# A change to a kernel

A Trainium2 kernel in raw Bass. Each change is traced through the code before it is run; then its result is given, and at the end why.

## The inputs

The reference program's inputs, by name, type and shape:

~~~text
x: float32 [64, 32, 256]
cond_2048: float32 [64, 256]
L0_cond_ada_w: float32 [256, 1536]
L0_cond_ada_b: float32 [1536]
L0_cond_qkv_w: float32 [256, 6144]
L0_cond_qkv_b: float32 [6144]
L0_cond_out_w: float32 [2048, 256]
L0_cond_out_b: float32 [256]
L0_cond_ffn_w1: float32 [256, 1024]
L0_cond_ffn_b1: float32 [1024]
L0_cond_ffn_w2: float32 [1024, 256]
L0_cond_ffn_b2: float32 [256]
L1_cond_W_ih: float32 [256, 768]
L1_cond_W_hh: float32 [256, 768]
L1_cond_b_ih: float32 [768]
L1_cond_b_hh: float32 [768]
L2_cond_rms_weight: float32 [256]
L2_cond_Wk: float32 [256, 256]
L2_cond_Wo: float32 [256, 256]
L2_cond_ln_gamma: float32 [256]
L2_cond_ln_beta: float32 [256]
L3_cond_coupling: float32 [256, 256]
L3_cond_bias: float32 [256]
~~~

## The kernel

This version passes the check below. Parts that the changes do not touch are left out, as marked.

~~~python
import numpy as np
import concourse.bass as bass
from concourse import mybir
F32 = mybir.dt.float32
F32R = mybir.dt.float32r
BF16 = mybir.dt.bfloat16
ACT = mybir.ActivationFunctionType
ALU = mybir.AluOpType
AX = mybir.AxisListType
P = 128
B, T, D = 64, 32, 256
KC = D // P
TOK = B * T
NG = 4
GT = TOK // NG
GB = B // NG
NT = GT // P
BT = P // T
HEADS, DH = 16, 128
NU = 4
HU = HEADS // NU
INNER = HEADS * DH
MLP = 4 * D
MC = MLP // P
NBLK, BLK = 8, T // 8
DT, EPSILON, ALPHA, BETA, CLAMP = 0.01, 0.08, 0.7, 0.8, 20.0
LN_EPS = 1e-6
WARM_GRU, WARM_START = 10, 12
C_ = DT / 2
A_ = EPSILON * C_
SHIFT = ALPHA / BETA
K2 = 1 - A_ * BETA
K3 = 1 - A_ * BETA * K2
K4 = 1 - 2 * A_ * BETA * K3
K5 = 1 - (A_ * BETA / 3) * (1 + 2 * K2 + 2 * K3 + K4)
W1 = (A_ * C_ / 3) * (1 - BETA * (2 * A_ - 2 * A_ ** 2 * BETA + 2 * A_ ** 3 * BETA ** 2))
W2 = (A_ * C_ / 3) * (2 - BETA * (2 * A_ - 2 * A_ ** 2 * BETA))
W3 = (A_ * C_ / 3) * (2 - 2 * A_ * BETA)
W4 = A_ * C_ / 3
Q_IN_Z3, Q_IN_Z4, Q2_IN_Z4 = 1 + 2 * A_ ** 2 * BETA * C_, 1 + 2 * A_ ** 3 * BETA ** 2 * C_, 1 + 2 * A_ ** 2 * BETA * C_
assert np.float32(Q_IN_Z3) == np.float32(Q_IN_Z4) == np.float32(Q2_IN_Z4) == np.float32(1)
VEC = {}
_at = 0
for _name, _n in (("ada_b", 12), ("qkv_b", 48), ("out_b", 2), ("ffn_b1", 8), ("ffn_b2", 2), ("b_ih", 6),
                  ("b_hh", 6), ("rms_w", 2), ("ln_gamma", 2), ("ln_beta", 2), ("l3_bias", 2)):
    VEC[_name] = _at
    _at += _n
NVEC = _at
SHIFT1, SCALE1, GATE1, SHIFT2, SCALE2, GATE2 = range(6)
ADA_FIRST = 4
IDLE_LOAD, IDLE_FIRST = 40, 16
SOFT = ("max", "sub", "sum", "recip", "norm", "tr0", "tr1", "tr2", "tr3")
GATE = ("gate0", "add0", "gate1", "add1")
FIRST_GATES = (0, 1, 2, 4, 3, 5)
LN2_MOD = ("norm", "scale0", "scale1", "shift0", "shift1")
SUMS1 = NG - 2
LAG = 2
GRU_PE = ("r0", "r1", "z0", "hn0", "z1", "hn1")
GRU_DVE = ("pre_r0", "pre_r1", "pre_z0", "r_hn0", "pre_n0", "z_h0", "pre_z1", "zc_n0", "r_hn1", "h0", "pre_n1",
           "z_h1", "zc_n1", "h1")
GRU_ACT = ("r0", "z0", "zc0", "n0", "r1", "zc1", "z1", "n1")
# ... lines 62 to 71 stand in the diff
            "mul0", "att0", "att1", "recip", "awo")
POOL_PE = ("score06", "rms06", "score7", "rms7", "blocks0", "blocks1", "sum")
POOL_ACT = ("copy0", "square0", "copy1", "square1", "ln06", "inv06", "sq06", "square7", "ln7", "inv7", "sq7", "exp", "blocks1")
RK_FIRST = ("V3", "V4", "sq1", "V5", "D1a", "D1b")
LOG_EXP, EXP_TANH = "natural_log_exp_and_others", "exp_and_others"
OLD = NBLK - 1
RK_START = 3
RK_ACT_START = 2 - 5
def at(step, events, name):
    return step * len(events) + events.index(name) + 1
def rk_pool_count(step, name):
    return 1 + at(step, RK_POOL, name) - (1 if step >= 0 else 0)
def build(nc, xT, cond, ada_w, qkv_w, out_w, ffn_w1, ffn_w2, w_ih, w_hh, wk, wo, coup, vecs, out):
    from contextlib import ExitStack
    ctx = ExitStack()
    base = (nc.sbuf_base + 127) // 128 * 128
    end = nc.sbuf_usable_end
    KB = 1024
    def place(name, shape, dtype, offset):
        size = (int(np.prod(shape[1:])) * (2 if dtype == BF16 else 4) + 31) // 32 * 32
        assert offset + size <= end, (name, offset + size, end)
        return nc.alloc_sbuf_tensor_at(name, shape, dtype, offset=offset), offset + size
    def row(at_, *tiles):
        made = []
        for name, shape, dtype in tiles:
            t, at_ = place(name, shape, dtype, at_)
            made.append(t)
        return (*made, at_)
    with ctx:
        x_all, ada, vec, cnd, ones, eps_t, gb, idle, ones_r, perm = row(
            base, ("x_all", [P, KC, TOK], F32), ("ada", [P, 12, B], F32), ("vec", [P, NVEC], F32),
            ("cnd", [P, KC, B], F32), ("ones", [P, P], F32),
            ("eps_t", [P, 8], F32), ("gb", [P, 8], F32), ("idle", [P, P], BF16), ("ones_r", [P, P], F32R))
        W_hi, W_lo, a_w = row(perm, ("W_hi", [P, NU, KC, 3, HU * DH], F32R), ("W_lo", [P, NU, KC, 3, HU * DH], F32R))
        (wo_hi, wo_lo, stage, rs, x_hi0, x_lo0, x_hi1, x_lo1, qk, V, Pr, BD, o_hi, o_lo, mx, sm, a_end) = row(
            a_w, ("wo_hi", [P, HEADS, D], F32R), ("wo_lo", [P, HEADS, D], F32R), ("stage", [P, 3, HU * DH], F32),
            ("rs", [P, GT], F32),
            ("x_hi0", [P, KC, GT], F32R), ("x_lo0", [P, KC, GT], F32R),
            ("x_hi1", [P, KC, GT], F32R), ("x_lo1", [P, KC, GT], F32R),
            ("qk", [P, 2, 2, GT], F32), ("V", [P, NT, HU * DH], F32), ("Pr", [P, NT * HU, T], F32),
            ("BD", [P, NT * HU, P], F32), ("o_hi", [P, 2, GT], F32R), ("o_lo", [P, 2, GT], F32R),
            ("mx", [P, NT * HU], F32), ("sm", [P, NT * HU], F32))
        x_off = a_w + 32 * KB + 6 * KB + 2 * KB
        sq0, xc0, sq1, xc1, x_end = row(x_off, ("sq0", [P, KC, GT], F32), ("xc0", [P, KC, GT], F32),
                                        ("sq1", [P, KC, GT], F32), ("xc1", [P, KC, GT], F32))
        x_hi, x_lo, xc, sq = (x_hi0, x_hi1), (x_lo0, x_lo1), (xc0, xc1), (sq0, sq1)
        q_off = perm + 2 * 48 * KB + 32 * KB + 6 * KB + 4 * KB * 2 + 2 * KB + 8 * KB
        early, early_end = place("early", [P, 3, HU * DH], F32, x_off + 8 * KB)
        assert early_end <= x_end
        ada_sb, _ = place("ada_sb", [P, KC, 6 * D], F32, q_off)
        (f1_raw, f2_raw, f1_hi, f1_lo, g_hi, f2_hi, f2_lo, m_hi0, m_lo0, g_lo, m_hi1, m_lo1, f_w) = row(
            perm, ("f1_raw", [P, KC, MLP], F32), ("f2_raw", [P, MC, D], F32),
            ("f1_hi", [P, KC, MLP], F32R), ("f1_lo", [P, KC, MLP], F32R), ("g_hi", [P, MC, GT], F32R),
            ("f2_hi", [P, MC, D], F32R), ("f2_lo", [P, MC, D], F32R),
            ("m_hi0", [P, KC, GT], F32R), ("m_lo0", [P, KC, GT], F32R), ("g_lo", [P, MC, GT], F32R),
            ("m_hi1", [P, KC, GT], F32R), ("m_lo1", [P, KC, GT], F32R))
        m_hi, m_lo = (m_hi0, m_hi1), (m_lo0, m_lo1)
        assert f_w <= a_w
        (xtb, xtb_end) = row(a_w, ("xtb", [P, KC, T + 1, B], F32))
        (xorig, fc, fsq, frs, gel, ysc, ih_raw, hh, ih_hi, ih_lo, wk_sb, wo_sb, cp, blk, blk_part, f_end) = row(
            xtb_end, ("xorig", [P, KC, TOK], F32), ("fc", [P, KC, GT], F32),
            ("fsq", [P, KC, GT], F32), ("frs", [P, GT], F32), ("gel", [P, 2, GT], F32), ("ysc", [P, KC, GT], F32),
            ("ih_raw", [P, KC, 3 * D], F32), ("hh", [P, KC, 3 * D], F32),
            ("ih_hi", [P, KC, 3 * D], F32R), ("ih_lo", [P, KC, 3 * D], F32R),
            ("wk_sb", [P, KC, D], F32), ("wo_sb", [P, KC, D], F32), ("cp", [P, KC, D], F32),
# ... lines 137 to 148 left out
        (wqr, wo_c, wo_m, s_mx, s_rs, att, awo_sb, blk_old, s_end) = row(
            perm + 80 * KB, ("wqr", [P, KC, P], F32), ("wo_c", [P, KC, D], F32), ("wo_m", [P, KC], F32), ("s_mx", [P, 2, B], F32),
# ... lines 151 to 153 left out
        RKN = ("q", "qraw", "q2", "q3", "q4", "w", "w4", "Z2", "Z3", "Z4", "E1", "U3", "U4", "V3", "V4", "m", "b4", "P", "D0", "D1", "D2", "th0", "th1")
        rk = {}
        off = xtb_end
        for n in RKN:
            rk[n], off = place("rk_" + n, [P, KC, B], F32, off)
        cpc, ident, db, off = row(off, ("cpc", [P, KC, D], F32), ("ident", [P, P], F32), ("db", [P, 8], F32))
        assert off <= xtb_end + 24 * KB
        ps = ctx.enter_context(nc.psum_tensor("ps", [P, 8, 512], F32))
        PJ = (0, 1)
        SB = 2
        OB = (3, 4)
        YB = (5, 6)
        TB = 7
# ... lines 167 to 170 left out
        RK_PSUM = (("t3", 0, 0), ("U2", 0, 1), ("s1", 0, 2), ("s2", 0, 3),
                   ("s3", 0, 2), ("s4", 0, 3), ("qsq", 1, 0), ("V5", 6, 0))
        for n, bank, slot in RK_PSUM:
            rk[n] = ps[:, bank, KC * B * slot:KC * B * (slot + 1)].rearrange("p (c b) -> p c b", b=B)
        RK_BANK = ((SB, OB[0]), (OB[1], YB[0]))
        R_BANK, Z_BANK, N_BANK = (SB, OB[0]), (OB[1], YB[0]), (YB[1], TB)
        BLK_OUT = (TB, SB)
        MEAN_BANK, VAR_BANK = (*PJ, *PJ), (OB[0], TB, *PJ)
# ... lines 179 to 207 left out
        rk_pe, rk_act, rk_dve, rk_pool, rk0, db_done, id_ones, id_done, stored = (sem(n) for n in (
            "rk_pe", "rk_act", "rk_dve", "rk_pool", "rk0", "db_done", "id_ones", "id_done", "stored"))
        rk_th0, rk_first = sem("rk_th0"), sem("rk_first")
# ... lines 211 to 213 left out
        def ada_rows(which, g, c=None):
            lo = 2 * which
            bs = bass.ds(g * GB, GB) if not isinstance(g, int) else slice(g * GB, g * GB + GB)
            if c is not None:
                return ada[:, lo + c, bs].unsqueeze(2).to_broadcast([P, GB, T])
            return ada[:, lo:lo + 2, bs].unsqueeze(3).to_broadcast([P, KC, GB, T])
# ... lines 220 to 230 left out
        def batch_part(tile, c, lo, hi):
            return tile[:, c, 0:GT].rearrange("p (t b) -> p t b", b=B)[:, :, lo:hi]
# ... lines 233 to 244 left out
        def _(sp):
            def flat(tile):
                return tile[:, :, :].rearrange("p a b -> p (a b)")
            first = ADA_FIRST * P
            sp.dma_start(x_all[:, :, 0:GT], xT[:, :, 0:GT]).then_inc(ld_x0, 16)
            sp.dma_start(cnd[:, :, :], cond).then_inc(ld_v, 16)
            sp.dma_start(ada_sb[:, :, 0:first], ada_w[:, :, 0:first]).then_inc(ld_ada, 16)
# ... lines 252 to 254 left out
            sp.dma_start(ada_sb[:, :, first:], ada_w[:, :, first:]).then_inc(ld_ada2, 16)
# ... lines 256 to 258 left out
            for u in range(1, NU + 1):
# ... lines 260 to 268 left out
                sp.dma_start(stage[:, 0:2, :].rearrange("p a b -> p (a b)"),
                             out_w[:, HU * (u - 1) * D:HU * u * D]).then_inc(ld_stage, 16)
# ... lines 271 to 284 left out
            for i, (lo, hi) in enumerate(((0, 8), (8, 16), (16, 24), (24, T - 1))):
                sp.wait_ge(rk_pool, rk_pool_count(hi, "store"))
                sp.dma_start(out[:, :, lo:hi, :], xtb[:, :, lo:hi, :]).then_inc(stored, 16)
# ... lines 288 to 291 left out
        def _(pe):
            start_counts(pe, "pe")
            def three(out_, pairs, first=True, last=True):
                n = 3 * len(pairs)
                i = 0
                for lh, ll, rh, rl in pairs:
                    for lhsT, rhs in ((lh, rh), (ll, rh), (lh, rl)):
                        r = pe.matmul(out_, lhsT, rhs, start=first and i == 0, stop=last and i == n - 1)
                        i += 1
                return r
            def stat(src, s):
                for c in range(KC):
                    r = pe.matmul(ps[:, TB, :], ones[:, :], src[c], start=c == 0, stop=c == KC - 1)
                r.then_inc(s, 1)
            def stat_of_sum(src, s):
                pe.wait_ge(ones_done, 1)
                pe.matmul(ps[:, TB, :], ones_r[:, :], src[:, 1, :], start=True, stop=False)
                pe.matmul(ps[:, TB, :], ones_r[:, :], src[:, 0, :], start=False, stop=True).then_inc(s, 1)
# ... lines 310 to 334 left out
            def proj(n, ng, u, piece):
# ... lines 336 to 354 left out
                else:
                    t, hs = "qk".index(kind), slice(i * DH, i * DH + DH)
                    tiles = [(W_hi[:, u, c, t, hs], W_lo[:, u, c, t, hs], xh[:, c, :], xl[:, c, :]) for c in range(KC)]
                    if n == 0 and p == 0:
                        three(o, tiles[0:1], last=False)
                        pe.wait_ge(x1_lo, 1)
                        r = three(o, tiles[1:], first=False)
# ... lines 362 to 385 left out
            def head_sum(U, u, h, g):
# ... lines 387 to 392 left out
                for c in range(KC):
                    cs = slice(c * P, c * P + P)
                    r = three(ps[:, YB[c], :], [(wo_hi[:, k, cs], wo_lo[:, k, cs], o_hi[:, h % 2, :], o_lo[:, h % 2, :])],
                              first=k == 0, last=k == HEADS - 1)
                r.then_inc(out_done, 1)
            def ada_tiles(lo, hi, home):
                for j in range(lo, hi):
# ... lines 400 to 470 left out
            def down(k):
# ... lines 472 to 482 left out
                for c in range(KC):
                    cs = slice(c * P, c * P + P)
                    r = three(ps[:, ACC[g][c], :], [(f2_hi[:, m, cs], f2_lo[:, m, cs], g_hi[:, m, :], g_lo[:, m, :])],
                              first=m == 0, last=m == MC - 1)
# ... lines 487 to 490 left out
            def norm_sum(u, g, last):
                if last:
# ... lines 493 to 511 left out
            def keep_warm(n, bank=TB):
                for _ in range(n):
                    pe.matmul(ps[:, bank, 0:P], idle[:, :], idle[:, :], start=True, stop=True)
            def input_gates(j, lo, hi):
                for i in range(lo, hi):
# ... lines 517 to 534 left out
            def state_tile(t, part, c, k, bank, twice=True):
                ms = slice((KC * part + c) * P, (KC * part + c) * P + P)
                h_ = ht[:, t % 2, k, :]
                if twice:
# ... lines 539 to 593 left out
                state_tile(t, 0, 1, 1, R_BANK, False).then_inc(gru_pe, 1)
                state_tile(t, 1, 0, 1, Z_BANK).then_inc(gru_pe, 1)
                state_tile(t, 2, 0, 1, N_BANK, False).then_inc(gru_pe, 1)
                state_tile(t, 1, 1, 0, Z_BANK)
                state_tile(t, 1, 1, 1, Z_BANK).then_inc(gru_pe, 1)
                state_tile(t, 2, 1, 0, N_BANK)
                state_tile(t, 2, 1, 1, N_BANK, False).then_inc(gru_pe, 1)
                if t == 0:
                    pe.wait_ge(iw_lo, 1)
                    input_gates(0, 0, 36)
                j, s_ = t // 8, t % 8
                if j < NG - 1:
                    input_gates(j + 1, GI_STEPS[s_ - 1] if s_ else 0, GI_STEPS[s_])
                else:
                    pool_ahead(t)
            pe.wait_ge(h0, 1)
            pe.wait_ge(gel_done, 2 * MC * NG)
            for t in range(T):
                recur(t)
            def keys7_mm():
                pe.wait_ge(blk7, 1)
                for c in range(KC):
                    for k in range(KC):
                        r = pe.matmul(ps[:, SB, c * B:c * B + B], wk_sb[:, k, c * P:c * P + P], blk[:, k, OLD, :],
                                      start=k == 0, stop=k == KC - 1)
                r.then_inc(p_keys, 1)
            def score7():
                pe.wait_ge(p_dve, at(0, POOL_DVE, "copy7"))
                for k in range(KC):
                    r = pe.matmul(ps[:, OB[1], 0:B], wqr[:, k, :], keys[:, k, OLD * B:], start=k == 0, stop=k == KC - 1)
                r.then_inc(p_pe, 1)
            def rms7():
                pe.wait_ge(p_act, at(0, POOL_ACT, "square7"))
                for k in range(KC):
                    r = pe.matmul(ps[:, OB[0], 0:B], ones[:, :], keys2[:, k, OLD * B:], start=k == 0, stop=k == KC - 1)
                r.then_inc(p_pe, 1)
            def blocks_out(c, k):
                r = pe.matmul(ps[:, BLK_OUT[c], :], wo_c[:, k, c * P:c * P + P],
                              blk[:, k, :, :].rearrange("p n b -> p (n b)"), start=k == 0, stop=k == KC - 1)
                if k == KC - 1:
                    r.then_inc(p_pe, 1)
            def weight_sum():
                pe.wait_ge(id_done, 1)
                pe.wait_ge(p_act, at(0, POOL_ACT, "exp"))
                pe.wait_ge(p_dve, at(0, POOL_DVE, "scaled7"))
                for n in range(NBLK):
                    r = pe.matmul(ps[:, OB[0], 0:B], ident[:, :], s_at[:, n, :], start=n == 0, stop=n == NBLK - 1)
                r.then_inc(p_pe, 1)
            def variance(j):
                rows = yt2[:, :, 8 * j:8 * j + 8, :]
                if j in (1, 2):
                    pe.wait_ge(p_pair, j)
                    pe.matmul(ps[:, VAR_BANK[j], :], ones[:, :], rows[:, 0].rearrange("p t b -> p (t b)"), start=True,
                              stop=True).then_inc(p_var, 1)
                    return
                pe.wait_ge(p_sq, j + 1)
                for c in range(KC):
                    r = pe.matmul(ps[:, VAR_BANK[j], :], ones[:, :], rows[:, c].rearrange("p t b -> p (t b)"),
                                  start=c == 0, stop=c == KC - 1)
                r.then_inc(p_var, 1)
            def twice(ap):
                return ap.unsqueeze(1).to_broadcast([P, 2, B])
# ... lines 656 to 668 stand in the diff
                tanh_done(t, k, "b")
# ... lines 670 to 675 stand in the diff
                coupled(k, 1, 0, False, False)
# ... lines 677 to 682 stand in the diff
            rms7()
            blocks_out(0, 1)
            blocks_out(1, 0)
            blocks_out(1, 1)
            pe.wait_ge(rk_th0, KC)
            pe.wait_ge(p_dve, at(0, POOL_DVE, "scaled7"))
            for c in range(KC):
                coupled(1, c, 0, True, False)
                coupled(1, c, 1, False, False)
            weight_sum()
            mean_mm(2)
            mean_mm(3)
            for j in range(4):
                variance(j)
# ... lines 697 to 720 stand in the diff
            def ln_square(g):
                act.wait_ge(ln_dve, 2 * g + 1)
                act.activation(sq[g % 2][:, :, :], xc[g % 2][:, :, :], ACT.Square).then_inc(ln_act, 1)
            def ln_sqrt(g):
                act.wait_ge(ln_pe, 2 * g + 2)
                if g == 1:
                    act.wait_ge(x1_lo, 1)
                if g > 1:
                    act.wait_ge(ln_pool, 3 * (g - 1))
                act.activation(rs[:, :], ps[:, TB if g else OB[1], :], ACT.Sqrt, bias=eps_t[:, 0:1]).then_inc(ln_act, 1)
            def high(g):
                act.wait_ge(ln_pool, 3 * g)
                act.activation(x_hi[g % 2][:, :, :], xc[g % 2][:, :, :], ACT.Copy).then_inc(x1_hi, 1)
            def query(n, u, h):
                act.wait_ge(proj_done, 12 * n + 2 * h + 1)
                if h >= 2 or n:
                    act.wait_ge(scores_done, 4 * n + h - 1)
                else:
                    act.wait_ge(ada_mm, 2)
                act.activation(qk[:, 0, h % 2, :], ps[:, PJ[0], :], ACT.Identity,
                               bias=col("qkv_b", HU * u + h)).then_inc(act_evac, 1)
            def value(n, i):
                act.wait_ge(proj_done, 12 * n + 8 + i + 1)
                if n:
                    act.wait_ge(pv_done, 1 + 4 * n)
                act.activation(V[:, i, :], ps[:, PJ[0], :], ACT.Copy).then_inc(act_evac, 1)
            def exp(U):
                act.wait_ge(soft, len(SOFT) * U + 2)
                act.activation(Pr[:, :, :], Pr[:, :, :], ACT.Exp, scale=DH ** -0.5).then_inc(exp_done, 1)
            def out_high(U, u, h):
                act.wait_ge(pv_done, 1 + 4 * U + h + 1)
                act.wait_ge(out_done, 1 + 4 * U + max(h - 1, 0))
                act.activation(o_hi[:, h % 2, :], ps[:, OB[h % 2], :], ACT.Identity,
                               bias=col("qkv_b", 2 * HEADS + HU * u + h)).then_inc(ohi_done, 1)
            act.preload_act_table(ACT.Sqrt)
            act.wait_ge(consts, 1)
            for c in range(KC):
                act.wait_ge(*((ln_dve, 1) if c else (cen0, 1)))
                act.activation(sq[0][:, c, :], xc[0][:, c, :], ACT.Square).then_inc(ln_act if c else sqr0, 1)
            ln_sqrt(0)
            for c in range(KC):
                act.wait_ge(mod0, 3 + 3 * c)
                act.activation(x_hi[0][:, c, :], xc[0][:, c, :], ACT.Copy).then_inc(hi0, 1)
            act.preload_act_table(ACT.Exp)
            for h in range(HU):
                query(0, 0, h)
            value(0, 0)
            exp(0)
            value(0, 2)
            def l2_square(g):
                act.wait_ge(l2_dve, 2 * g + 1)
                act.activation((fsq if g else sq[0])[:, :, :], (fc if g else xc[0])[:, :, :], ACT.Square).then_inc(l2_act, 1)
            def l2_sqrt(g):
                act.wait_ge(l2_pe, 2 * g + 2)
                if g > 1:
                    act.wait_ge(l2_mod, at(g - 2, LN2_MOD, "norm"))
                act.activation((frs if g else rs)[:, :], ps[:, TB, :], ACT.Sqrt, bias=eps_t[:, 0:1]).then_inc(l2_act, 1)
            def m_high(g):
                if g == 0:
                    act.wait_ge(proj_done, 12 * (NU * (NG - 1) + 2))
                if g == 1:
                    act.wait_ge(proj_done, 12 * NU * NG)
# ... lines 783 to 796 left out
            def attention(g, last):
                for u in range(NU):
                    U = NU * g + u
                    n, un = U + 1, (u + 1) % NU
                    project = not (last and u == NU - 1)
# ... lines 802 to 810 left out
                    if u == 0 and not last:
                        ln_square(g + 1)
                    if u == 1 and not last:
                        ln_sqrt(g + 1)
                    if u == 2 and not last:
                        high(g + 1)
                    if u == 0 and last:
                        l2_square(0)
                    if u == 1 and last:
                        l2_sqrt(0)
                    if u == 2 and last:
# ... lines 822 to 824 left out
                    if u == 2 and last:
# ... lines 826 to 865 left out
            def recur(t):
# ... lines 867 to 878 left out
                def first(*numbers):
# ... lines 880 to 882 left out
                first(0, 1)
                reset(0)
                first(2)
# ... lines 886 to 888 left out
                first(3)
                candidate(0)
                reset(1)
                first(4)
# ... lines 893 to 895 left out
                first(5)
# ... lines 897 to 906 left out
            def first_tanh():
                act.wait_ge(rk_dve, RK_START - 1)
                for c in range(KC):
                    act.activation(rk["th1"][:, c, :], rk["qraw"][:, c, :], ACT.Tanh).then_inc(rk_th0, 1)
            def first_scaled():
                for name, factor in (("V3", K3), ("V4", K4)):
                    act.activation(rk[name][:, :, :], rk["P"][:, :, :], ACT.Copy, scale=factor).then_inc(rk_first, 1)
                act.activation(rk["w4"][:, :, :], rk["qraw"][:, :, :], ACT.Square, scale=(C_ / 3) ** 0.5).then_inc(rk_first, 1)
# ... lines 915 to 939 left out
            act.activation(rk["V5"][:, :, :], rk["P"][:, :, :], ACT.Copy, scale=K5).then_inc(rk_first, 1)
# ... lines 941 to 951 left out
            def drive(t):
                if t in (8, 16, 24):
                    act.wait_ge(p_fin, t // 8)
                for c in range(KC):
                    act.activation(rk[f"D{t % 3}"][:, c, :], xtb[:, c, min(t, T), :], ACT.Identity, scale=C_,
                                   bias=db[:, c:c + 1]).then_inc(rk_first if t == 1 else rk_act, 1)
            def scaled(name, factor):
                act.activation(rk[name][:, :, :], rk["P"][:, :, :], ACT.Copy, scale=factor).then_inc(rk_act, 1)
# ... lines 960 to 972 left out
            for t in range(T):
                def dve_done(name, step=t):
                    act.wait_ge(rk_dve, RK_START + at(step, RK_DVE, name))
                def tanhs(k, src, step, names):
                    for c in range(KC):
                        if step >= 0:
                            dve_done(names[c], step)
                        act.activation(rk[f"th{k % 2}"][:, c, :], rk[src][:, c, :], ACT.Tanh).then_inc(rk_act, 1)
                def square(src, factor):
                    act.activation(rk["qsq"][:, :, :], rk[src][:, :, :], ACT.Square, scale=factor ** 0.5).then_inc(rk_act, 1)
                if t:
                    dve_done("P", t - 1)
                    scaled("V5", K5)
                    tanhs(1, "qraw", t - 1, ("qa", "qb"))
                    dve_done("q")
                    square("q", C_ / 3)
                    scaled("V4", K4)
                tanhs(2, "q2", t, ("q2a", "q2b"))
                square("q2", C_ / 3)
# ... lines 992 to 995 left out
                tanhs(3, "q3", t, ("q3a", "q3b"))
                square("q3", 2 * C_ / 3)
                drive(t + 2)
                tanhs(4, "q4", t, ("q4a", "q4b"))
                square("q4", C_ / 9)
# ... lines 1001 to 1004 left out
        def _(dve):
            start_counts(dve, "dve")
            dve.memset(idle[:, :], 0.0)
            dve.memset(ones[:, :], 1.0 / D)
# ... lines 1009 to 1011 left out
            def ln_center(g):
# ... lines 1013 to 1017 left out
                dve.tensor_tensor(xc[g % 2][:, :, :], group(x_all, g),
                                  ps[:, TB, :].unsqueeze(1).to_broadcast([P, KC, GT]), ALU.subtract).then_inc(ln_dve, 1)
# ... lines 1020 to 1064 left out
            def l2_center(g):
# ... lines 1066 to 1070 left out
                dve.tensor_tensor((fc if g else xc[0])[:, :, :], group(x_all, g),
                                  ps[:, TB, :].unsqueeze(1).to_broadcast([P, KC, GT]), ALU.subtract).then_inc(l2_dve, 1)
# ... lines 1073 to 1109 left out
            def ada_add(lo, hi, home):
                for j in range(lo, hi):
# ... lines 1112 to 1115 left out
            for c in range(KC):
                dve.tensor_tensor(xc[0][:, c, :], group(x_all, 0, c), ps[:, TB, :], ALU.subtract).then_inc(ln_dve if c else cen0, 1)
# ... lines 1118 to 1149 left out
            def attention(g, last):
                for u in range(NU):
                    U = NU * g + u
                    n, un = U + 1, (u + 1) % NU
                    project = not (last and u == NU - 1)
# ... lines 1155 to 1163 left out
                    if u == 0 and not last:
                        ln_center(g + 1)
                    if u == 0 and last:
# ... lines 1167 to 1169 left out
                    if u == 1 and not last:
                        ln_recip(g + 1)
                    if u == 2 and not last:
                        low(g + 1)
                    if u == 1 and last:
                        l2_recip(0)
                    if u == 2 and last:
# ... lines 1177 to 1266 left out
            step("wo_mean", dve.tensor_scalar(wo_m[:, :], wo_m[:, :], 1.0 / D, None, ALU.mult))
            done("wo_mean")
            step("wo_c", dve.tensor_tensor(wo_c[:, :, :], wo_sb[:, :, :], wo_m[:, :].unsqueeze(2).to_broadcast([P, KC, D]),
                                           ALU.subtract))
            def prepare_rk(t):
                if t == 1:
                    dve.wait_ge(ffn_out, KC * NG)
                    dve.tensor_scalar(db[:, 0:KC], vec[:, VEC["l3_bias"]:VEC["l3_bias"] + KC], C_, -C_ * SHIFT, ALU.mult,
                                      ALU.add).then_inc(db_done, 1)
                if t == 2:
                    dve.tensor_scalar(cpc[:, :, :], cp[:, :, :], C_, None, ALU.mult)
                if t == 3:
                    dve.tensor_copy(rk["qraw"][:, :, :], cnd[:, :, :])
                if t == 4:
                    dve.tensor_scalar(rk["P"][:, :, :], cnd[:, :, :], C_, -C_ * SHIFT, ALU.mult, ALU.add).then_inc(rk_dve, 1)
# ... lines 1282 to 1285 left out
            def recur(t):
# ... lines 1287 to 1291 left out
                def mine(name):
                    dve.wait_ge(gru_dve, at(t, GRU_DVE, name))
# ... lines 1294 to 1306 left out
                def pre_n(c):
                    mine(f"r_hn{c}")
# ... lines 1309 to 1315 left out
                def state(c):
                    if t > 1:
                        dve.wait_ge(gru_out, t - 1)
                    mine(f"zc_n{c}")
                    dve.tensor_tensor(new[:, c, :], zn[:, c, :], zh[:, c, :], ALU.add).then_inc(gru_dve, 1)
                def inputs(first, later):
                    if t % 8 == 0:
                        dve.wait_ge(gi_act, 6 * (t // 8) + (later if t else first))
# ... lines 1324 to 1354 left out
                dve.wait_ge(p_act, at(0, POOL_ACT, name))
            resid = s_wb[:, :, :].rearrange("p n b -> p (n b)")
            def scored(part, cols, score_ps, rms_ps):
                act_done_(f"inv{part}")
                dve.wait_ge(p_pe, at(0, POOL_PE, f"score{part}"))
                step(f"scaled{part}", dve.tensor_tensor(scores_[:, cols], score_ps, s_rs[:, cols], ALU.mult))
                act_done_(f"sq{part}")
                step(f"resid{part}", dve.scalar_tensor_tensor(resid[:, cols], rms_ps, LN_EPS, s_r2[:, cols], ALU.add, ALU.mult))
                done(f"resid{part}")
                step(f"score{part}", dve.scalar_tensor_tensor(scores_[:, cols], resid[:, cols], 3.0, scores_[:, cols],
                                                              ALU.subtract, ALU.mult))
            dve.wait_ge(p_keys, KC + 1)
            step("copy7", dve.tensor_copy(keys[:, :, OLD * B:], ps[:, SB, 0:KC * B].rearrange("p (c b) -> p c b", b=B)))
            scored("06", old, ps[:, PJ[0], 0:OLD * B], ps[:, PJ[1], 0:OLD * B])
            done("score06")
            step("max06", dve.reduce_max(s_mx[:, 1, :], s_sc[:, 0:OLD, :].rearrange("p n b -> p b n"), axis=AX.X))
            scored("7", new, ps[:, OB[1], 0:B], ps[:, OB[0], 0:B])
            done("score7")
            step("score_max", dve.tensor_tensor(s_mx[:, 1, :], s_mx[:, 1, :], s_sc[:, OLD, :], ALU.max))
            done("score_max")
            step("score_sub", dve.tensor_tensor(s_at[:, :, :], s_sc[:, :, :], s_mx[:, 1, :].unsqueeze(1).to_broadcast(spread),
                                                ALU.subtract))
            act_done_("exp")
            dve.wait_ge(p_pe, at(0, POOL_PE, "blocks0"))
            step("mul0", dve.tensor_tensor(s_wb[:, :, :], ps[:, BLK_OUT[0], :].rearrange("p (n b) -> p n b", b=B), s_at[:, :, :],
                                           ALU.mult))
            done("mul0")
            step("att0", dve.reduce_sum(att[:, 0, :], s_wb[:, :, :].rearrange("p n b -> p b n"), axis=AX.X))
            dve.wait_ge(p_mul1, 1)
            step("att1", dve.reduce_sum(att[:, 1, :], s_wb1[:, :, :].rearrange("p n b -> p b n"), axis=AX.X))
            dve.wait_ge(p_pe, at(0, POOL_PE, "sum"))
            step("recip", dve.reciprocal(s_mx[:, 0, :], ps[:, OB[0], 0:B]))
            done("recip")
            awo = ps[:, SB, 0:KC * B].rearrange("p (c b) -> p c b", b=B)
            sum_inverse = s_mx[:, 0, :].unsqueeze(1).to_broadcast([P, KC, B])
            step("awo", dve.tensor_tensor(awo, att[:, :, :], sum_inverse, ALU.mult))
            dve.tensor_tensor(awo_sb[:, :, :], att[:, :, :], sum_inverse, ALU.mult).then_inc(p_awo, 1)
            done("awo")
            def add_att(j):
                dve.wait_ge(p_cen, 2 * j + 2)
                for c in range(KC):
                    rows = yt[:, c, 8 * j:8 * j + 8, :]
                    r = dve.tensor_tensor(rows, rows, awo[:, c, :].unsqueeze(1).to_broadcast([P, 8, B]), ALU.add)
                r.then_inc(p_y, 1)
            add_att(0)
            center(2, 0)
            center(2, 1)
            add_att(2)
            center(3, 0)
            center(3, 1)
            add_att(3)
            dve.wait_ge(p_dev, 2)
            for c in range(KC):
                r = dve.scalar_tensor_tensor(quarter(yt, 0, c), quarter(yt, 0, c), col("ln_gamma", c), ps[:, VAR_BANK[0], :],
                                             ALU.mult, ALU.mult)
            r.then_inc(p_norm, 1)
            dve.wait_ge(p_norm, 1)
            dve.wait_ge(p_beta, 1)
            dve.tensor_tensor(quarter(xtb, 0), quarter(xtb, 0), quarter(yt, 0), ALU.add).then_inc(rk0, 1)
            r_ = {n: rk[n][:, :, :] for n in rk}
            STT = dve.scalar_tensor_tensor
            M, Ad, Su = ALU.mult, ALU.add, ALU.subtract
# ... lines 1417 to 1422 stand in the diff
                def pool(name, step=t):
                    dve.wait_ge(rk_pool, rk_pool_count(step, name))
                def act_done(name):
                    dve.wait_ge(rk_act, RK_ACT_START + at(t, RK_ACT, name))
                def coupling(k, c):
                    dve.wait_ge(rk_pe, 8 * t + 2 * (k - 1) + c + 1)
                    return ps[:, RK_BANK[k % 2][c], 0:B]
                def half(name, c):
                    return rk[name][:, c, :]
                def inc(r):
                    r.then_inc(rk_dve, 1)
                if t:
                    mine("qb", t - 1)
                    inc(dve.tensor_scalar(r_["q"], r_["qraw"], CLAMP, -CLAMP, ALU.min, ALU.max))
                else:
                    inc(dve.tensor_copy(r_["q"], r_["qraw"]))
# ... lines 1439 to 1451 stand in the diff
                inc(dve.tensor_tensor(half("q2", 1), coupling(1, 1), half("w", 1), Su))
                pool("U3", t - 1)
                inc(STT(r_["t3"], r_["q"], 0.5, r_["U3"], M, Ad))
# ... lines 1455 to 1464 stand in the diff
                inc(dve.tensor_tensor(half("q3", 1), coupling(2, 1), half("w", 1), Su))
# ... lines 1466 to 1472 stand in the diff
                inc(STT(r_["w"], r_["qsq"], -2 * C_, r_["q3"], Ad, M))
                a3 = coupling(3, 0)
                mine("w3")
                inc(STT(half("q4", 0), a3, 2.0, half("w", 0), M, Su))
                inc(STT(half("q4", 1), coupling(3, 1), 2.0, half("w", 1), M, Su))
# ... lines 1478 to 1494 stand in the diff
            for c in range(KC):
                dve.wait_ge(rk_pe, 8 * T - KC + c + 1)
                dve.wait_ge(rk_dve, ended + 1)
                inc(STT(rk["qraw"][:, c, :], ps[:, RK_BANK[0][c], 0:B], 1 / 3, rk["w4"][:, c, :], M, Su))
            for c in range(KC):
                dve.wait_ge(rk_dve, ended + 2 + c)
                inc(dve.tensor_scalar(rk["q"][:, c, :], rk["qraw"][:, c, :], CLAMP, -CLAMP, ALU.min, ALU.max))
            for c in range(KC):
                dve.wait_ge(rk_dve, ended + 4 + c)
                r = dve.tensor_tensor(xtb[:, c, T - 1, :], xtb[:, c, T - 1, :], rk["q"][:, c, :], ALU.add)
            r.then_inc(last_row, 1)
        @block.gpsimd
        def _(pool):
            TT, TS = pool.tensor_tensor, pool.tensor_scalar
            def modulate(buf, factors, which_scale, which_shift, g, s_dve, s_pool, before=0):
                pool.wait_ge(s_dve, 2 * (g + before) + 2)
                TT(buf[:, :, :], buf[:, :, :], factors[:, :].unsqueeze(1).to_broadcast([P, KC, GT]), ALU.mult).then_inc(s_pool, 1)
                pool.wait_ge(s_pool, 3 * g + 1)
                b4 = buf[:, :, :].rearrange("p c (b t) -> p c b t", t=T)
                for i, (which, op) in enumerate(((which_scale, ALU.mult), (which_shift, ALU.add))):
                    for c in range(KC):
                        r = TT(b4[:, c], b4[:, c], ada_rows(which, g + before, c), op)
                    r.then_inc(s_pool, 1)
                    if i == 0:
                        pool.wait_ge(s_pool, 3 * g + 2)
            first = (BD[:, 0:12, :].rearrange("p a b -> p (a b)"), stage[:, :, :].rearrange("p a b -> p (a b)"))
            for kc in range(KC):
                pool.wait_ge(ld_w[kc], 16)
                TS(W_hi[:, 0, kc, :, :].rearrange("p a b -> p (a b)"), first[kc], 1.0, 0.0, ALU.mult, ALU.add).then_inc(w_hi0, 1)
            pool.wait_ge(w_hi0, 1)
            TT(W_lo[:, 0, 0, 0:2, :].rearrange("p a b -> p (a b)"), first[0][:, 0:2 * HU * DH],
               W_hi[:, 0, 0, 0:2, :].rearrange("p a b -> p (a b)").bitcast(F32), ALU.subtract).then_inc(w_lo0, 1)
            pool.wait_ge(ada_dn, 1)
            pool.wait_ge(x1_lo, 1)
            pool.wait_ge(w_hi0, 2)
            for kc in range(KC):
                TT(W_lo[:, 0, kc, 2, :], first[kc][:, 2 * HU * DH:], W_hi[:, 0, kc, 2, :].bitcast(F32), ALU.subtract).then_inc(w_v, 1)
            n = 0
            def split(hi, lo, src):
                nonlocal n
                pool.wait_ge(*((ld_stage, 16 * n) if n else (ld_early, 16)))
                TS(hi, src, 1.0, 0.0, ALU.mult, ALU.add).then_inc(pool_w, 1)
                pool.wait_ge(pool_w, 2 * n + 1)
                TT(lo, src, hi.bitcast(F32), ALU.subtract).then_inc(pool_w, 1)
                n += 1
            flat = stage[:, :, :].rearrange("p a b -> p (a b)")
            for u in range(1, NU + 1):
                for kc in range(KC if u < NU else 0):
                    split(W_hi[:, u, kc, :, :].rearrange("p a b -> p (a b)"),
                          W_lo[:, u, kc, :, :].rearrange("p a b -> p (a b)"), flat if n else early[:, :, :].rearrange("p a b -> p (a b)"))
                hs = slice(HU * (u - 1), HU * u)
                split(wo_hi[:, hs, :].rearrange("p a b -> p (a b)"), wo_lo[:, hs, :].rearrange("p a b -> p (a b)"),
                      flat[:, 0:HU * D])
            parts = 0
            def split_sum(a, b, to, to_r, done):
                nonlocal parts
                TT(to[:, 0, :], a, b, ALU.add).then_inc(sum_part, 1)
                pool.wait_ge(sum_part, 2 * parts + 1)
                TS(to_r[:, 1, :], to[:, 0, :], 1.0, 0.0, ALU.mult, ALU.add).then_inc(sum_part, 1)
                pool.wait_ge(sum_part, 2 * parts + 2)
                TT(to_r[:, 0, :], to[:, 0, :], to_r[:, 1, :].bitcast(F32), ALU.subtract).then_inc(done, 1)
# ... lines 1556 to 1581 left out
            def ffn_low(lo, hi, src, unit, s_w):
                pool.wait_ge(proj_done, 12 * (NU * (NG - 1) + unit))
                pool.wait_ge(s_w, 1)
                TT(lo[:, :, :], src[:, :, :], hi[:, :, :].bitcast(F32), ALU.subtract).then_inc(s_w, 1)
# ... lines 1586 to 1669 left out
            r_ = {n: rk[n][:, :, :] for n in rk}
            pool.memset(r_["m"], 1.0).then_inc(id_ones, 1)
            pool.wait_ge(id_ones, 1)
            pool.affine_select(ident[:, :], rk["m"][:, :, :].rearrange("p c b -> p (c b)"), [[-1, P]], ALU.is_equal, 0.0, base=0,
# ... lines 1674 to 1707 left out
            TT(r_["U3"], r_["D0"], r_["V3"], ALU.subtract).then_inc(rk_pool, 1)
            pool.wait_ge(rk0, 1)
            def keep(t):
                if t in (8, 16, 24):
                    pool.wait_ge(p_fin, t // 8)
                pool.wait_ge(rk_dve, RK_START + at(t + 1, RK_DVE, "q"))
                TT(xtb[:, :, t, :], xtb[:, :, t, :], r_["q"], ALU.add).then_inc(rk_pool, 1)
            for t in range(T):
                drow, dnext = r_[f"D{t % 3}"], r_[f"D{(t + 1) % 3}"]
                def dve_(name):
                    pool.wait_ge(rk_dve, RK_START + at(t, RK_DVE, name))
# ... lines 1719 to 1726 left out
                TT(r_["U4"], drow, r_["V4"], ALU.subtract).then_inc(rk_pool, 1)
                dve_("q2b")
                TT(r_["m"], r_["q2"], r_["q"], ALU.subtract).then_inc(rk_pool, 1)
                pool.wait_ge(rk_pool, rk_pool_count(t, "m"))
                TT(r_["b4"], r_["U4"], r_["m"], ALU.add).then_inc(rk_pool, 1)
                if t < 18:
                    dve_("Z4")
                    late_rows(t)
                if t + 1 < T:
                    act_("V3")
                    TT(r_["U3"], dnext, r_["V3"], ALU.subtract).then_inc(rk_pool, 1)
# ... lines 1738 to 1740 left out
def kernel(**inputs):
# ... lines 1742 to 1745 left out
    arrays = {
        "xT": _features(a["x"].reshape(TOK, D).T),
# ... lines 1748 to 1750 left out
        "out_w": _features(a["L0_cond_out_w"]).reshape(P, HEADS * D),
# ... lines 1752 to 1769 left out
    return np.ascontiguousarray(o.transpose(3, 2, 1, 0)).reshape(B, T, D)
~~~

## The check

Each version is built for the chip and then run in the instruction-level simulator with its race detector on. The run must end, and the outputs must be finite and agree with the reference within bounds. A version can fail by a data race, a semaphore race, a deadlock, NaN or inf, wrong values, a read of memory that it has not written, or a refusal by the build. The simulator fills memory that was never written with NaN and refuses most reads of bytes that still belong to an earlier tile.

## Change 1, to the kernel above

~~~diff
--- before.py
+++ after.py
@@ -62,10 +62,10 @@
 GI_STEPS = (4, 9, 13, 18, 22, 27, 31, 36)
 RK_ACT = ("V5", "th1a", "th1b", "sq1", "V4", "th2a", "th2b", "sq2", "th3a", "th3b", "sq3", "Da", "Db", "th4a", "th4b",
           "sq4", "V3")
-RK_DVE = ("q", "U2", "Z2", "w1", "q2a", "q2b",
-          "t3", "s1", "Z3", "w2", "q3a", "q3b",
+RK_DVE = ("q", "U2", "w1", "Z2", "q2a", "q2b",
+          "t3", "s1", "w2", "Z3", "q3a", "q3b",
           "s2", "Z4", "s3", "w3", "q4a", "q4b",
-          "s4", "P", "w4", "E1", "qa", "qb")
+          "s4", "w4", "P", "qa", "E1", "qb")
 RK_POOL = ("store", "U4", "m", "b4", "U3")
 POOL_DVE = ("score_vec", "wo_sum", "wqr", "wo_mean", "wo_c", "copy7", "scaled06", "resid06", "score06", "max06", "scaled7", "resid7", "score7",
             "score_max", "score_sub",
@@ -656,13 +656,15 @@
             def coupled(k, c, kk, first, last):
                 th, w = rk[f"th{k % 2}"][:, kk, :], cpc[:, kk, c * P:c * P + P]
                 if last:
-                    return pe.matmul(ps[:, RK_BANK[k % 2][c], 0:B], w, th, start=first, stop=last)
-                return pe.matmul(ps[:, RK_BANK[k % 2][c], 0:2 * B], w, twice(th), start=first, stop=last)
+                    return pe.matmul(ps[:, RK_BANK[k % 2][c], 0:B], w, th, start=first, stop=last, skip_group_check=True)
+                return pe.matmul(ps[:, RK_BANK[k % 2][c], 0:2 * B], w, twice(th), start=first, stop=last, skip_group_check=True)
             def linear(k, z):
                 for c in range(KC):
-                    pe.matmul(ps[:, RK_BANK[k % 2][c], 0:2 * B], ident[:, :], twice(rk[z][:, c, :]), start=True, stop=False)
+                    pe.matmul(ps[:, RK_BANK[k % 2][c], 0:2 * B], ident[:, :], twice(rk[z][:, c, :]), start=True, stop=False, skip_group_check=True)
             def tanh_done(t, k, half):
                 pe.wait_ge(rk_act, RK_ACT_START + at(t, RK_ACT, f"th{k}{half}"))
+            def fill(columns):
+                pe.matmul(ps[:, TB, 0:columns], ident[:, :], cpc[:, 0, 0:columns], start=True, stop=True)
             def chunks_in_turn(t, k):
                 tanh_done(t, k, "a")
                 coupled(k, 0, 0, False, False)
@@ -670,6 +672,7 @@
                 coupled(k, 0, 1, False, True).then_inc(rk_pe, 1)
                 coupled(k, 1, 0, False, False)
                 coupled(k, 1, 1, False, True).then_inc(rk_pe, 1)
+                fill(192)
             def chunks_together(t, k):
                 tanh_done(t, k, "a")
                 coupled(k, 0, 0, False, False)
@@ -677,6 +680,8 @@
                 tanh_done(t, k, "b")
                 coupled(k, 0, 1, False, True).then_inc(rk_pe, 1)
                 coupled(k, 1, 1, False, True).then_inc(rk_pe, 1)
+                fill(192)
+                fill(P)
             keys7_mm()
             blocks_out(0, 0)
             score7()
@@ -697,24 +702,21 @@
             def first_evaluation():
                 pe.wait_ge(rk_dve, RK_START)
                 for c in range(KC):
-                    pe.matmul(ps[:, RK_BANK[1][c], 0:B], ident[:, :], rk["E1"][:, c, :], start=False, stop=True).then_inc(rk_pe, 1)
+                    pe.matmul(ps[:, RK_BANK[1][c], 0:B], ident[:, :], rk["E1"][:, c, :], start=False, stop=True, skip_group_check=True).then_inc(rk_pe, 1)
             for t in range(T):
                 if t:
                     pe.wait_ge(rk_dve, RK_START + at(t - 1, RK_DVE, "E1"))
-                    linear(1, "E1")
                     chunks_together(t, 1)
                 else:
                     first_evaluation()
                 pe.wait_ge(rk_dve, RK_START + at(t, RK_DVE, "Z2"))
-                linear(2, "Z2")
                 if t == 0:
+                    linear(2, "Z2")
                     keep_warm(WARM_START)
                 chunks_in_turn(t, 2)
                 pe.wait_ge(rk_dve, RK_START + at(t, RK_DVE, "Z3"))
-                linear(3, "Z3")
                 chunks_together(t, 3)
                 pe.wait_ge(rk_dve, RK_START + at(t, RK_DVE, "Z4"))
-                linear(4, "Z4")
                 chunks_in_turn(t, 4)
         @block.scalar
         def _(act):
@@ -1417,6 +1419,9 @@
             dve.wait_ge(rk_dve, RK_START - 1)
             dve.wait_ge(rk_act, 2)
             dve.tensor_tensor(r_["E1"], r_["D0"], r_["P"], Su).then_inc(rk_dve, 1)
+            def seed(k):
+                lo = RK_BANK[k % 2][0]
+                return ps[:, lo:lo + KC, 0:B]
             for t in range(T):
                 def mine(name, step=t):
                     dve.wait_ge(rk_dve, RK_START + at(step, RK_DVE, name))
@@ -1439,13 +1444,14 @@
                 if t == 0:
                     dve.wait_ge(p_dev, 5)
                 inc(STT(r_["U2"], r_["P"], -K2, r_[f"D{t % 3}"], M, Ad))
-                mine("U2")
-                inc(STT(r_["Z2"], r_["q"], 1 - A_ * C_, r_["U2"], M, Ad))
                 if t:
                     act_done("sq1")
                 else:
                     dve.wait_ge(rk_first, 1 + RK_FIRST.index("sq1"))
+                mine("q")
                 inc(STT(r_["w"], r_["qsq" if t else "w4"], -(C_ + 1), r_["q"], Ad, M))
+                mine("U2")
+                inc(STT(seed(2) if t else r_["Z2"], r_["q"], 1 - A_ * C_, r_["U2"], M, Ad))
                 a1 = coupling(1, 0)
                 mine("w1")
                 inc(dve.tensor_tensor(half("q2", 0), a1, half("w", 0), Su))
@@ -1455,10 +1461,11 @@
                 if t == 0:
                     dve.wait_ge(rk_first, 1 + RK_FIRST.index("V5"))
                 inc(STT(r_["s1"], r_["q"], W1, r_["V5"], M, Ad))
+                act_done("sq2")
+                mine("q2b")
+                inc(STT(r_["w"], r_["qsq"], -C_, r_["q2"], Ad, M))
                 mine("t3")
-                inc(STT(r_["Z3"], r_["q2"], -A_ * C_, r_["t3"], M, Ad))
-                act_done("sq2")
-                inc(STT(r_["w"], r_["qsq"], -C_, r_["q2"], Ad, M))
+                inc(STT(seed(3), r_["q2"], -A_ * C_, r_["t3"], M, Ad))
                 a2 = coupling(2, 0)
                 mine("w2")
                 inc(dve.tensor_tensor(half("q3", 0), a2, half("w", 0), Su))
@@ -1466,7 +1473,7 @@
                 pool("b4")
                 inc(STT(r_["s2"], r_["q2"], W2, r_["s1"], M, Ad))
                 mine("q3b")
-                inc(STT(r_["Z4"], r_["q3"], 2 * (1 - A_ * C_), r_["b4"], M, Ad))
+                inc(STT(seed(4), r_["q3"], 2 * (1 - A_ * C_), r_["b4"], M, Ad))
                 mine("s2")
                 inc(STT(r_["s3"], r_["q3"], W3, r_["s2"], M, Ad))
                 act_done("sq3")
@@ -1478,17 +1485,17 @@
                 mine("q4b")
                 if t < T - 1:
                     inc(STT(r_["s4"], r_["q4"], W4, r_["s3"], M, Ad))
-                    mine("s4")
-                    inc(dve.tensor_scalar(r_["P"], r_["s4"], C_ * (CLAMP - SHIFT), C_ * (-CLAMP - SHIFT), ALU.min, ALU.max))
                 act_done("sq4")
                 inc(STT(r_["w4"], r_["qsq"], -(C_ + 1) / 3, r_["q4"], Ad, M))
                 if t == T - 1:
                     break
-                mine("P")
-                inc(dve.tensor_tensor(r_["E1"], r_[f"D{(t + 1) % 3}"], r_["P"], Su))
+                mine("s4")
+                inc(dve.tensor_scalar(r_["P"], r_["s4"], C_ * (CLAMP - SHIFT), C_ * (-CLAMP - SHIFT), ALU.min, ALU.max))
                 a4 = coupling(4, 0)
                 mine("w4")
                 inc(STT(half("qraw", 0), a4, 1 / 3, half("w4", 0), M, Su))
+                mine("P")
+                inc(dve.tensor_tensor(seed(1), r_[f"D{(t + 1) % 3}"], r_["P"], Su))
                 inc(STT(half("qraw", 1), coupling(4, 1), 1 / 3, half("w4", 1), M, Su))
             ended = RK_START + at(T - 1, RK_DVE, "q4b")
             dve.wait_ge(p_fin, 3)
~~~

### Trace

1. Hunks in the diff's order.
 - Lines 62-71: `RK_DVE` swaps w1/Z2 and w2/Z3; its tail becomes `"s4", "w4", "P", "qa", "E1", "qb"`. Still 24 names.
 - `coupled`, `linear`: `skip_group_check=True` is added. New `fill(columns)` writes bank 7 from `ident` and `cpc`.
 - `chunks_in_turn` gains `fill(192)`; `chunks_together` gains `fill(192)` and `fill(P)`.
 - PE loop: `linear` stays only for k=2 at t=0; k=1, 3 and 4 lose it, and so does k=2 later.
 - DVE: new `seed(k)`, a [P, 2, B] view of two banks.
 - DVE step: w1 moves before Z2 with `mine("q")`; Z2 goes to `seed(2)` when t>0.
 - w2 moves before Z3 with `mine("q2b")`; Z3 goes to `seed(3)`.
 - Z4 goes to `seed(4)`.
 - P moves after w4; E1 goes to `seed(1)` between qa and qb.

2. Names against increments. A middle trip issues q, U2, w1, Z2, q2a, q2b (counts 1-6), then t3, s1, w2, Z3, q3a, q3b (7-12), then s2, Z4, s3, w3, q4a, q4b (13-18), then s4, w4, P, qa, E1, qb (19-24). That is the new tuple exactly. At t = 31 s4 is skipped, w4 is increment 19, and the loop breaks. The tail waits `ended + 1`, where `ended` is the count of q4b (18), so it still meets w4. Counts agree.

3. Operands of the seeds. `RK_BANK` is ((2, 3), (4, 5)), so `ps[:, lo:lo + KC, 0:B]` takes banks 2-3 for even k and 4-5 for odd k, shape [128, 2, 64] fp32. VectorE may write 4-byte dtypes to PSUM. Tensor inputs: Z2 has q in SBUF and U2 in bank 0; Z3 has q2 in SBUF and t3 in bank 0; Z4 has q3 and b4 in SBUF; E1 has D and P in SBUF. The Trainium skill's PSUM page allows at most one PSUM tensor input to a VectorE instruction, and none has two. Legal.

4. Does a matmul without start add to the DVE's seed, or overwrite it? The same page states that VectorE writes neither set nor clear the written bits, and that a matmul without the flag adds only where the bit is set. So each seeded column needs a bit from an earlier matmul, with no later clear.
 - Banks 4, 5: `coupled(1, c, 0, True, False)` before the loop starts a group over columns 0:128 and sets their bits. Afterwards come `weight_sum` (bank 3), `mean_mm(2)` and `mean_mm(3)` (MEAN_BANK entries are banks 0 and 1), the variances (banks 3, 7, 0, 1) and then the loop. None starts a group in 4 or 5.
 - Banks 2, 3: variance(0) starts in bank 3, but before t=0's `linear(2, "Z2")`, which starts both banks over 0:128 and sets those bits. k=4 at t=0 and every later even k find them set.
 - `fill` and `keep_warm` start groups in bank 7, so their clears stay in bank 7.
 Thus 0:64 is set for every seeded evaluation, and the product adds to the seed.

5. What becomes of columns 64:128? Non-last couplings write 0:2B through `twice(th)`; the seed replaces only 0:B. Columns 64:128 therefore keep accumulating across steps. Their starting values come from matmuls, every addend is a bounded tanh times `cpc`, and a bank gets at most about 128 additions, so they stay finite. Every read through `coupling` and the final `ps[:, RK_BANK[0][c], 0:B]` stops at 64. Harmless.

6. Can a seed land while its bank is in use?
 - `seed(2)` at t: the last use is k=4 of t-1. `coupling(4, 1)` waited `rk_pe` for 8(t-1)+8, and `mine("qb", t - 1)` before q covers both DVE reads.
 - `seed(3)`: k=1 of t was read by q2a and q2b; `coupling(1, 1)` waits 8t+2 and `mine("q2b")` now precedes w2.
 - `seed(4)`: k=2 was read by q3a and q3b; `mine("q3b")` stands directly above.
 - `seed(1)`: k=3 was read by q4a and q4b; `mine("q4b")` stands earlier, and `coupling(3, 1)` shows its matmuls ended.
 Matmuls complete in program order, so waiting for a chunk's last one covers the earlier ones.

7. Does PE wait for the seed, and is any bank shared at that moment? PE waits `E1` of t-1 for k=1, then Z2, Z3 and Z4 of t, each before the chunks. Those counts sit on the seeding instructions. During `seed(1)` PE may run k=4 in banks 2-3; during `seed(2)` k=1 in banks 4-5; `seed(3)` overlaps k=2 in banks 2-3; `seed(4)` overlaps k=3 in 4-5. Fills use bank 7. No bank is shared. DVE reading bank 2 as chunk 0 while PE writes bank 3 touches different banks.

8. `fill` operands and its bank. `cpc[:, 0, 0:192]` lies inside D = 256, and the output of 192 fp32 columns fits a bank. `cpc` is already the weight of `coupled`; `ident` was waited for by `id_done` in `weight_sum`. Is bank 7 still holding variance(1) for a reader? The first fill follows chunks_in_turn(0, 2), after PE waits for Z2 of t=0, which follows U2 and its `p_dev` wait at 5. Which readers those five counts name is left out. `keep_warm(WARM_START)`, unchanged, already overwrites bank 7 at the same point, so the fill meets no reader that this write has not met. RK_PSUM uses banks 0, 1 and 6 only. No new conflict shown.

9. Moved reads and writes of SBUF.
 - w1 overwrites `w`, last read by q4a and q4b of t-1; qb was awaited. It reads q after `mine("q")` and qsq after `sq1`.
 - w2 overwrites `w` read by q2a and q2b, and needs q2: `mine("q2b")` covers both.
 - Z3 needs t3 and q2: `mine("t3")` and the earlier q2b wait.
 - P needs s4 (`mine("s4")`) and overwrites a tile read by ACT's V5 and V4; `act_done("sq4")` now precedes it and RK_ACT places both before sq4. DVE's U2 also read it, long awaited.
 - E1 reads P after `mine("P")`. D1 at t=0 was issued on ACT under `rk_first`; the `act_done("sq4")` wait still stands before E1.
 - qsq: ACT's next square waits for q2b, q3b, q4b or the next q, each after the w that read it.

10. Does the new order close a cycle? P now waits for sq4, which needs q4, already written. V3's order in RK_ACT is after sq4; its printed wait is left out, but nothing before sq4 in the printed loop needs P of this t. qa needs k=4 on PE, which needs Z4 and th4. E1 comes after qa, and k=1 of t+1 needs E1 and th1; qa needs neither. At t=0 w1 precedes Z2 and waits for `sq1` of RK_FIRST; the printed `first_scaled` takes only P and qraw. Pool's U3 waits for V3 and DVE's t3 waits for U3 of t-1. No cycle.

11. Forecast. The riskiest access is the matmul adding onto a DVE seed. It is closed by `coupled(1, c, 0, True, False)` for banks 4-5 and by `linear(2, "Z2")` at t=0 for banks 2-3, with no start there afterwards. Overwrite races close on the `mine`, `coupling` and `act_done` waits. Small doubt remains over left-out lines and the builder's handling of `skip_group_check`. A pass is expected.

Verdict before the run: it passes the check (chance of passing: 88 in 100).

### Result

The version passed the check. It also gave the right result on a Trainium2 chip.

## Why change 1 passed

A near version failed with a data race:

~~~text
RaceCondition: Single-core race (core 0)
READ(rk_q_144) without proper synchronization with prior op WRITE(rk_q_144) which is DVE instruction #932, but this READ is only synchronized with DVE instructions through #930.
Prior Instruction I-10303 : DVE TensorCopy out=[dt.float32@rk_q_144_set:[[128, 128], [1, 128]]] in=[dt.float32@rk_qraw_145_set:[[128, 128], [1, 128]]]  update:S[rk_dve]++1
[cut]
~~~

From that version to this one:

~~~diff
--- before.py
+++ after.py
@@ -1449,4 +1449,5 @@
                 else:
                     dve.wait_ge(rk_first, 1 + RK_FIRST.index("sq1"))
+                mine("q")
                 inc(STT(r_["w"], r_["qsq" if t else "w4"], -(C_ + 1), r_["q"], Ad, M))
                 mine("U2")
~~~

The easiest place to break is the same-engine read of `q`. The old order put w1 behind `mine("U2")`, so that wait covered q as well. The change moves w1 ahead of it and adds `mine("q")`.

The near version lacks exactly that line. Its message names the prior write, the DVE `TensorCopy` from `qraw` to `q`, which is `inc(dve.tensor_copy(r_["q"], r_["qraw"]))` of step 0, instruction #932; the reader was synchronized only through #930. The message as printed does not name the reading instruction. Likely it is w1, `inc(STT(r_["w"], r_["qsq" if t else "w4"], ...))`: U2 does not read q, and Z2 reads it after `mine("U2")`.

The Trainium skill's VectorE page gives the rule: the pipeline drain does not make a same-engine read-after-write safe; a semaphore wait does.

The seeds hold by a second set of lines. `coupled(1, c, 0, True, False)` sets the written bits of banks 4 and 5, and `linear(2, "Z2")` at step 0 those of banks 2 and 3. No later start in those banks clears them, so each matmul adds to the DVE's value.

The trace in hindsight. The forecast was right. Step 9 closed the near version's race with "It reads q after `mine("q")`"; steps 4, 6 and 7 closed the seeds. Recounted: 24 increments with q4b the 18th and E1 the 23rd; seed banks 2-3 and 4-5.

Step 5's "at most about 128" is a loose upper bound: the wide couplings are 64 for each bank of the even evaluations (2 and 3) and 65 for each of the odd ones (4 and 5).

Step 8 rested partly on left-out lines, the five `p_dev` counts, and step 10 on V3's unprinted wait. The pass settles both for this version in the simulator, along with the doubt about `skip_group_check`. The correct chip result supports adding onto the seeds there.

To carry over. When an instruction is moved ahead of a wait in a hand-synchronized VectorE stream, list every operand which that wait covered and check that each is still covered by a wait or an explicit drain, same-engine writes included.
